# Wider padded MoE slot rows with a shorter load ring, and the ones matrices built on the chip instead of taken from the constant table

A Trainium2 kernel in raw Bass, reviewed for correctness before it was run.

## The reference

~~~python
import numpy as np
import jax
import jax.numpy as jnp
def _softmax(x, axis=-1):
    return jax.nn.softmax(x, axis=axis)
def _gelu(x):
    return jax.nn.gelu(x, approximate=True)
def _silu(x):
    return jax.nn.silu(x)
def _sigmoid(x):
    return jax.nn.sigmoid(x)
def _layernorm(x, axis=-1, eps=1e-05):
    m = jnp.mean(x, axis=axis, keepdims=True)
    v = jnp.var(x, axis=axis, keepdims=True)
    return (x - m) / jnp.sqrt(v + eps)
def _scatter_add(tgt, idx, src, axis=0):
    return tgt.at[idx].add(src)
def _segment_sum(src, seg, n):
    return jax.ops.segment_sum(src, seg, n)
kernel_name = 'mk_flamingo_gated_d1_seqx_r4_eba8a0'
def setup_inputs(seed: int=0):
    np.random.seed(seed)
    _w = jnp.asarray
    def _rec_inputs():
        import jax
        import jax.numpy as jnp
        _rk = jax.random.key(seed)
        x = -0.0005207 + 1.001 * jax.random.normal(jax.random.fold_in(_rk, 1), (2, 1024, 256), jnp.float32)
        _lenS = 1024 - jax.random.randint(jax.random.fold_in(_rk, 7), (2,), 0, max(1, 1024 // 4) + 1, jnp.int32)
        _lenS2 = 77 - jax.random.randint(jax.random.fold_in(_rk, 8), (2,), 0, max(1, 77 // 4) + 1, jnp.int32)
        _ctx_1024P = jax.random.normal(jax.random.fold_in(_rk, 11), (2, 16, 256), jnp.float32)
        _ctx_1024c = jax.random.dirichlet(jax.random.fold_in(_rk, 511), 0.3 * jnp.ones((16,), jnp.float32), (2, 77))
        _ctx_1024t = jnp.einsum('bsk,bkd->bsd', _ctx_1024c, _ctx_1024P)
        _ctx_1024t = _ctx_1024t * jax.lax.rsqrt(jnp.mean(jnp.square(_ctx_1024t)) + 1e-12) * 0.953939
        ctx_1024 = 4.13588e-05 + 0.999923 * (_ctx_1024t + 0.3 * jax.random.normal(jax.random.fold_in(_rk, 611), (2, 77, 256), jnp.float32))
        _g = jax.random.normal(jax.random.fold_in(_rk, 9001), (2, 1), jnp.float32)
        _g = jnp.sign(_g) * jnp.maximum(jnp.abs(_g), 1.0) + (_g == 0) * 1.0
        g_xattn = _g[0]
        g_ffn = _g[1]
        return (x, ctx_1024, g_xattn, g_ffn)
    x, ctx_1024, g_xattn, g_ffn = _rec_inputs()
    def _L0_xattn_setup():
        import jax, jax.numpy as jnp
        import numpy as np
        D_MODEL = 256
        N_HEADS = 16
        HEAD_DIM = D_MODEL // N_HEADS
        key = jax.random.key(seed)
        ks = jax.random.split(key, 10)
        B, Lq, Lkv = (4, 128, 512)
        s = 1.0 / np.sqrt(D_MODEL)
        return {'q': jax.random.normal(ks[0], (B, Lq, D_MODEL), jnp.float32), 'kv': jax.random.normal(ks[1], (B, Lkv, D_MODEL), jnp.float32), 'Wq': jax.random.normal(ks[2], (D_MODEL, D_MODEL), jnp.float32) * s, 'bq': jnp.zeros((D_MODEL,), jnp.float32), 'Wk': jax.random.normal(ks[3], (D_MODEL, D_MODEL), jnp.float32) * s, 'bk': jnp.zeros((D_MODEL,), jnp.float32), 'Wv': jax.random.normal(ks[4], (D_MODEL, D_MODEL), jnp.float32) * s, 'bv': jnp.zeros((D_MODEL,), jnp.float32), 'Wo': jax.random.normal(ks[5], (D_MODEL, D_MODEL), jnp.float32) * s, 'bo': jnp.zeros((D_MODEL,), jnp.float32)}
    _L0_xattn_all = _L0_xattn_setup()
    _L0_xattn_in = {k: v for k, v in _L0_xattn_all.items() if k in ('Wq', 'bq', 'Wk', 'bk', 'Wv', 'bv', 'Wo', 'bo')}
    del _L0_xattn_all
    def _L0_ffn_setup():
        import jax, jax.numpy as jnp
        import numpy as np
        D, H, E, K = (256, 256, 8, 2)
        def _moe(x, router_w, w_in, b_in, w_out, b_out):
            B, S, Dm = x.shape
            T = B * S
            x2 = x.reshape(T, Dm)
            logits = x2 @ router_w
            probs = jax.nn.softmax(logits, axis=-1)
            top_p, top_e = jax.lax.top_k(probs, K)
            flat_e = top_e.reshape(-1)
            flat_p = top_p.reshape(-1)
            tok = jnp.repeat(jnp.arange(T), K)
            order = jnp.argsort(flat_e)
            se, sp, st = (flat_e[order], flat_p[order], tok[order])
            xd = x2[st]
            N = xd.shape[0]
            h = jnp.zeros((N, H), x.dtype)
            for e in range(E):
                m = (se == e)[:, None]
                h = h + jnp.where(m, jax.nn.gelu(xd @ w_in[e] + b_in[e]), 0.0)
            y = jnp.zeros((N, Dm), x.dtype)
            for e in range(E):
                m = (se == e)[:, None]
                y = y + jnp.where(m, h @ w_out[e] + b_out[e], 0.0)
            y = y * sp[:, None]
            out = jnp.zeros((T, Dm), x.dtype).at[st].add(y)
            return out.reshape(B, S, Dm)
        key = jax.random.key(seed)
        ks = jax.random.split(key, 5)
        s = lambda k, shape, scale: jax.random.normal(k, shape, dtype=jnp.float32) * scale
        return {'input_batch': s(ks[0], (2, 128, D), 1.0), 'router_w': s(ks[1], (D, E), D ** (-0.5)), 'w_in': s(ks[2], (E, D, H), D ** (-0.5)), 'b_in': jnp.zeros((E, H), jnp.float32), 'w_out': s(ks[3], (E, H, D), H ** (-0.5)), 'b_out': jnp.zeros((E, D), jnp.float32)}
    _L0_ffn_all = _L0_ffn_setup()
    _L0_ffn_in = {k: v for k, v in _L0_ffn_all.items() if k in ('router_w', 'w_in', 'b_in', 'w_out', 'b_out')}
    del _L0_ffn_all
    return {'x': x, 'ctx_1024': ctx_1024, 'g_xattn': g_xattn, 'g_ffn': g_ffn, 'L0_xattn_Wq': _L0_xattn_in['Wq'], 'L0_xattn_bq': _L0_xattn_in['bq'], 'L0_xattn_Wk': _L0_xattn_in['Wk'], 'L0_xattn_bk': _L0_xattn_in['bk'], 'L0_xattn_Wv': _L0_xattn_in['Wv'], 'L0_xattn_bv': _L0_xattn_in['bv'], 'L0_xattn_Wo': _L0_xattn_in['Wo'], 'L0_xattn_bo': _L0_xattn_in['bo'], 'L0_ffn_router_w': _L0_ffn_in['router_w'], 'L0_ffn_w_in': _L0_ffn_in['w_in'], 'L0_ffn_b_in': _L0_ffn_in['b_in'], 'L0_ffn_w_out': _L0_ffn_in['w_out'], 'L0_ffn_b_out': _L0_ffn_in['b_out']}
def reference(x, ctx_1024, g_xattn, g_ffn, L0_xattn_Wq, L0_xattn_bq, L0_xattn_Wk, L0_xattn_bk, L0_xattn_Wv, L0_xattn_bv, L0_xattn_Wo, L0_xattn_bo, L0_ffn_router_w, L0_ffn_w_in, L0_ffn_b_in, L0_ffn_w_out, L0_ffn_b_out):
    import jax
    import jax.numpy as jnp
    def _L0_xattn_ref(q, kv, Wq, bq, Wk, bk, Wv, bv, Wo, bo):
        import jax, jax.numpy as jnp
        import numpy as np
        D_MODEL = 256
        N_HEADS = 16
        HEAD_DIM = D_MODEL // N_HEADS
        B, Lq, _ = q.shape
        Lkv = kv.shape[1]
        qh = (q @ Wq.T + bq).reshape(B, Lq, N_HEADS, HEAD_DIM)
        kh = (kv @ Wk.T + bk).reshape(B, Lkv, N_HEADS, HEAD_DIM)
        vh = (kv @ Wv.T + bv).reshape(B, Lkv, N_HEADS, HEAD_DIM)
        scale = 1.0 / np.sqrt(HEAD_DIM).astype(np.float32)
        scores = jnp.einsum('bqhd,bkhd->bhqk', qh, kh) * scale
        attn = jax.nn.softmax(scores, axis=-1)
        ctx = jnp.einsum('bhqk,bkhd->bqhd', attn, vh).reshape(B, Lq, D_MODEL)
        out = ctx @ Wo.T + bo
        return out
    def _L0_ffn_ref(input_batch, router_w, w_in, b_in, w_out, b_out):
        import jax, jax.numpy as jnp
        import numpy as np
        D, H, E, K = (256, 256, 8, 2)
        def _moe(x, router_w, w_in, b_in, w_out, b_out):
            B, S, Dm = x.shape
            T = B * S
            x2 = x.reshape(T, Dm)
            logits = x2 @ router_w
            probs = jax.nn.softmax(logits, axis=-1)
            top_p, top_e = jax.lax.top_k(probs, K)
            flat_e = top_e.reshape(-1)
            flat_p = top_p.reshape(-1)
            tok = jnp.repeat(jnp.arange(T), K)
            order = jnp.argsort(flat_e)
            se, sp, st = (flat_e[order], flat_p[order], tok[order])
            xd = x2[st]
            N = xd.shape[0]
            h = jnp.zeros((N, H), x.dtype)
            for e in range(E):
                m = (se == e)[:, None]
                h = h + jnp.where(m, jax.nn.gelu(xd @ w_in[e] + b_in[e]), 0.0)
            y = jnp.zeros((N, Dm), x.dtype)
            for e in range(E):
                m = (se == e)[:, None]
                y = y + jnp.where(m, h @ w_out[e] + b_out[e], 0.0)
            y = y * sp[:, None]
            out = jnp.zeros((T, Dm), x.dtype).at[st].add(y)
            return out.reshape(B, S, Dm)
        return _moe(input_batch, router_w, w_in, b_in, w_out, b_out)
    x = x + jnp.tanh(g_xattn[0]) * _L0_xattn_ref(_layernorm(x, axis=-1), ctx_1024, L0_xattn_Wq, L0_xattn_bq, L0_xattn_Wk, L0_xattn_bk, L0_xattn_Wv, L0_xattn_bv, L0_xattn_Wo, L0_xattn_bo)
    x = x + jnp.tanh(g_ffn[0]) * _L0_ffn_ref(_layernorm(x, axis=-1), L0_ffn_router_w, L0_ffn_w_in, L0_ffn_b_in, L0_ffn_w_out, L0_ffn_b_out)
    return x
_drawn_inputs = setup_inputs
def setup_inputs(seed=0):
    import zlib
    import numpy as np
    out = dict(_drawn_inputs(seed))
    spreads = {'L0_xattn_bq': (0.0, 0.268),
     'L0_xattn_bk': (0.0, 0.8),
     'L0_xattn_bv': (0.0, 0.1),
     'L0_xattn_bo': (0.0, 0.1),
     'L0_ffn_b_in': (0.0, 0.315),
     'L0_ffn_b_out': (0.0, 0.1)}
    factors = {}
    for name, (base, spread) in spreads.items():
        noise = np.random.default_rng([zlib.crc32(name.encode()), seed]).standard_normal(out[name].shape)
        drawn = base * np.exp(spread * noise) if base else spread * noise
        out[name] = jnp.asarray(drawn.astype(out[name].dtype))
    for name, factor in factors.items():
        out[name] = (out[name] * factor).astype(out[name].dtype)
    return out
~~~

## The kernel before

This version passed the check below.

Parts that the change does not touch are left out, as marked.

~~~python
from contextlib import ExitStack
import numpy as np
import concourse.bass as bass
from concourse import mybir
F32 = mybir.dt.float32
F32R = mybir.dt.float32r
F16 = mybir.dt.float16
I32 = mybir.dt.int32
U32 = mybir.dt.uint32
ALU = mybir.AluOpType
ACT = mybir.ActivationFunctionType
AX_X = mybir.AxisListType.X
P = 128
BATCH, SEQ, D = 2, 1024, 256
KV, NH, DH = 77, 16, 16
E, TOPK = 8, 2
TOK = BATCH * SEQ
TILES = TOK // P
BLK = 4
BLOCKS = TILES // BLK
BN = BLK * P
HH = NH // 2
HALF = HH * KV
CH = 5
CS = HALF // CH
CLEN = [CS] * (CH - 1) + [HALF - CS * (CH - 1)]
ROWS = [(0, 64), (0, 64), (0, P), (64, P), (64, P)]
UNITS = [(0, 3), (1, 4), (2,)]
ORDER = [k for unit in UNITS for k in unit]
CHEADS = [(CS * k // KV, (CS * k + CLEN[k] - 1) // KV + 1) for k in range(CH)]
MQ = 96
MH = 4
MCOLS = MQ + 2 * MH
VW = DH + 1
HT = TILES // BATCH
STAGES = [(0, 8), (8, 12), (12, 16)]
SIZE = [t1 - t0 for t0, t1 in STAGES]
GROUP = [0, 0, 1]
GT = [12, 4]
PAIRS = [GT[n] * P * TOPK for n in range(2)]
NT = [(PAIRS[n] - E) // P + E for n in range(2)]
JB = NT[0]
ALL = NT[0] + NT[1]
Q = TOPK * HT
SEGS = 3 * E
PACK = 8
WORDS = [-(-NT[n] // PACK) for n in range(2)]
LIST = WORDS[0] * PACK
XRING = 16
W = D + 1
XL = 8
HOLD = 13
YU = 5
YC_AT = JB + 9
COMBINE_AT = JB + 7
YRING = 16
EPS = 1e-5
AFTER = {
    "ranks_1": 0, "count_1": 0, "place_1": 1, "experts_1": 3, "split": 1, "project": 2, "residual": 3,
    "norm2": 5, "z2T": 6, "logits": 7, "take": 7, "exp": 7, "softmax_end": 8, "choose_0": 8, "choose_1": 9,
    "ranks": 10, "count": 10, "place": 11, "experts": 12,
}
def constants():
    p = np.arange(P)
    parts = {
        "ident": np.eye(P),
        "tri": (p[:, None] < p[None, :]),
        "mask_k": (p[:, None] // DH == np.arange(HH)[None, :]),
        "mask_v": np.stack([(CS * k + p)[:, None] // KV == np.arange(HH) for k in range(CH)], 1),
        "iota_t": np.broadcast_to(np.arange(LIST), (P, LIST)),
        "iota_e8": np.broadcast_to(np.arange(E) - E, (P, E)),
        "not_first_8": np.broadcast_to(np.arange(E * 8) % 8 != 0, (P, E * 8)),
        "not_first_4": np.broadcast_to(np.arange(E * 4) % 4 != 0, (P, E * 4)),
        "ones_s": np.ones((P, SEGS)),
        "step": np.broadcast_to(np.where(np.arange(SEGS) % E < E - 1, 1, 1 - E) * (np.arange(SEGS) < SEGS - 1),
                                (P, SEGS)),
        "bits": np.broadcast_to(float(E) ** (np.arange(LIST) % PACK), (P, LIST)),
        "out_row": p[:, None] + P * np.arange(TOPK * GT[0])[None, :],
        "ones_a": np.broadcast_to(((p == 0) | (p == 32))[:, None], (P, P)),
        "ones_b": np.broadcast_to(((p == 64) | (p == 96))[:, None], (P, P)),
        "sel": np.stack([(p[:, None] - MH * h == np.arange(HALF) // KV)
                         & (np.arange(HALF) // KV < MH)
                         | (p[:, None] - MQ - MH * h == np.arange(HALF) // KV - MH)
                         & (np.arange(HALF) // KV >= MH) for h in range(2)], 1),
    }
    place, cols, at = {}, [], 0
    for name, a in parts.items():
        a = np.asarray(a, np.float32).reshape(P, -1)
        place[name] = (at, at + a.shape[1])
        at += a.shape[1]
        cols.append(a)
    return np.ascontiguousarray(np.concatenate(cols, 1)), place
def empty_slots():
    t = np.zeros((NT[0] * P, W), np.float32)
    t[:, D] = PAIRS[0] + np.arange(NT[0] * P)
    return t
def build(nc, a, place):
    ctx = ExitStack()
    with ctx:
        early, late = ExitStack(), ExitStack()
        def sb(name, shape, dt, st=ctx):
            return st.enter_context(nc.sbuf_tensor(name, shape, dt))
        def sem(name):
            return ctx.enter_context(nc.semaphore(name))
        n_small = place["sel"][0]
        x_sb = sb("x_sb", [P, TILES, D], F32)
        cst = sb("cst", [P, n_small], F32)
        gates_in = sb("gates_in", [P, 2], F32)
        tg = sb("tg", [P, 2], F32)
        w_hi = [sb(f"w{n}_hi", [P, E * 2 * D], F32R) for n in ("in", "out")]
        w_lo = [sb(f"w{n}_lo", [P, E * 2 * D], F32R) for n in ("in", "out")]
        btab = sb("btab", [P, E * D], F32R)
        ones_a = sb("ones_a", [P, P], F32R)
        ones_b = sb("ones_b", [P, P], F32R)
        tri16 = sb("tri16", [P, 2, P], F16)
        lg = sb("lg", [P, TILES, E], F32)
# ... lines 117 to 136 left out
        ptop = sb("ptop", [P, TOPK, TILES], F32)
        dst_i = sb("dst_i", [P, ALL], U32)
        pos_u = sb("pos_u", [P, len(STAGES), Q], U32)
        ex_i = sb("ex_i", [1, WORDS[0] + WORDS[1]], I32)
# ... lines 141 to 199 left out
        ex_f = mo("ex_f", [1, LIST], F32)
        xg = mo("xg", [P, XRING, W], F32)
        xT_hi = mo("xT_hi", [P, 2, D], F32R)
        xT_lo = mo("xT_lo", [P, 2, D], F32R)
# ... lines 204 to 209 left out
        def pair(name):
            return ctx.enter_context(nc.psum_tensor(name, [P, 2, 512], F32))
# ... lines 212 to 217 left out
        slots = [nc.dram_tensor(f"slots{n}", [NT[n] * P, W], F32, kind="Internal").ap() for n in range(2)]
        y_rows = [nc.dram_tensor(f"y_rows{n}", [PAIRS[0] + NT[n] * P, D], F32, kind="Internal").ap()
# ... lines 220 to 227 left out
        s_second = [sem(f"s_second{s}") for s in range(len(STAGES))]
        pos_ready, row_ready, dst_ready = sem("pos_ready"), sem("row_ready"), sem("dst_ready")
        s_xl = [sem(f"s_xl{r}") for r in range(XL)]
        s_ys = [sem(f"s_ys{r}") for r in range(YRING)]
# ... lines 232 to 236 left out
        k_ps, kt_ready, v_ps, v_raw, v_ready, warm_ready = sem("k_ps"), sem("kt_ready"), sem("v_ps"), sem("v_raw"), sem("v_ready"), sem("warm_ready")
        kh_ready, kl_ready, k1_ready, ones_ready = sem("kh_ready"), sem("kl_ready"), sem("k1_ready"), sem("ones_ready")
        bo_ps, ob_ready, cst_ready, m_zero = sem("bo_ps"), sem("ob_ready"), sem("cst_ready"), sem("m_zero")
        bst_zero, bst_used, btab_ready, stage_used = sem("bst_zero"), sem("bst_used"), sem("btab_ready"), sem("stage_used")
# ... lines 241 to 276 left out
        def _(sp):
# ... lines 278 to 294 left out
            for g in range(2):
                sp.wait_ge(bst_zero, 1)
                if g:
                    sp.wait_ge(bst_used, 1)
                for row, name in ((0, "b_in"), (32, "b_in"), (64, "b_out"), (96, "b_out")):
                    sp.dma_start(z2a[row:row + 1, 0:BLK * D],
                                 a[name][:, g * BLK * D:(g + 1) * BLK * D]).then_inc(s_bst[g], 16)
            sp.wait_ge(wq_ready, 1)
# ... lines 303 to 316 left out
            def load_slots(j):
# ... lines 318 to 326 left out
                if j >= XL:
                    sp.wait_ge(xT_ps, j - XL + 1)
                if j >= XRING:
                    sp.wait_ge(dst_ready, j - XRING + 1)
                sp.dma_start(xg[:, j % XRING, :], slots[n][l * P:(l + 1) * P, :]).then_inc(s_xl[j % XL], 16)
            def load_outputs(n):
                for r in range(YRING):
# ... lines 334 to 350 left out
            sp.wait_ge(s_out, 16 * TILES // 2)
        @block.gpsimd
        def _(pool):
            step = [0]
            def link(ins):
                step[0] += 1
                ins.then_inc(pool_step, 1)
                pool.wait_ge(pool_step, step[0])
            def inv_std(which, n, src, done):
                pool.wait_ge(src, n + 1)
                if which or n >= 3:
                    pool.wait_ge((z_ready, z2_ready)[which], n)
                link(nc.gpsimd.tensor_scalar(veps[:, which, :], mv[:, which, :, 1], EPS, None, ALU.add))
                link(nc.gpsimd.tensor_tensor(rstd[:, which, :], veps[:, which, :], half[:], ALU.pow))
                nc.gpsimd.tensor_tensor(nb[:, which, :], nm[:, which, :], rstd[:, which, :],
                                        ALU.mult).then_inc(done, 1)
            def split_weights(u0, u1):
                for u in range(u0, u1):
                    e, which = u // 2, u % 2
                    sl = slice(e * 2 * D, (e + 1) * 2 * D)
                    pool.wait_ge(s_stage[u % 2], 16 * (u // 2 + 1))
                    link(nc.gpsimd.tensor_copy(w_hi[which][:, sl], stage[:, u % 2, :]))
                    nc.gpsimd.tensor_tensor(w_lo[which][:, sl], stage[:, u % 2, :],
                                            w_hi[which][:, sl].bitcast(F32),
                                            ALU.subtract).then_inc(stage_used, 1)
            nc.gpsimd.memset(z2a[:, 0:BLK * D], 0.0).then_inc(bst_zero, 1)
            link(nc.gpsimd.memset(half[:], -0.5))
            nc.gpsimd.memset(obias[:].bitcast(F32), 0.0).then_inc(m_zero, 1)
            nc.gpsimd.memset(m_sb[:].bitcast(F32), 0.0).then_inc(m_zero, 1)
            nc.gpsimd.memset(mx[:], 0.0).then_inc(m_zero, 1)
            def key_blocks(b, part, dst, done):
                for h in range(2):
                    nc.gpsimd.tensor_tensor(
                        dst[b][:, h, :].rearrange("p (h n) -> p h n", n=KV),
                        part[:, h, b * KV:(b + 1) * KV].unsqueeze(1).broadcast_to([P, HH, KV]),
                        c("mask_k").unsqueeze(2).broadcast_to([P, HH, KV]), ALU.mult).then_inc(done, 1)
            link(nc.gpsimd.memset(vb[:], 0.0))
            inv_std(0, 0, var1, rstd1)
            pool.wait_ge(k_ps, 2)
            nc.gpsimd.memset(mx_first, 0.0).then_inc(m_zero, 1)
            pool.wait_ge(wq_h, 1)
            nc.gpsimd.tensor_tensor(wq_lo[:].rearrange("p k n -> p (k n)"), stage[:, 0, :],
                                    wq_hi[:].rearrange("p k n -> p (k n)").bitcast(F32),
                                    ALU.subtract).then_inc(wq_ready, 1)
            pool.wait_ge(s_cst, 16)
            pool.wait_ge(kt_ready, 1)
            key_blocks(0, kT_lo, kb_lo, kl_ready)
            mask_v = c("mask_v").rearrange("p (k h) -> p k h", h=HH)
            vb5 = vb[:].rearrange("p b a k (h w) -> p b a k h w", w=VW)
            for n in range(BATCH * CH):
                b, k = n // CH, n % CH
                pool.wait_ge(v_raw, n + 1)
                h0, h1 = CHEADS[k]
                nh = h1 - h0
                nc.gpsimd.tensor_tensor(
                    vb5[0:CLEN[k], b, :, k, h0:h1, 0:DH],
                    c_sb[0:CLEN[k], n % BLK, 0:2 * nh * DH].rearrange("p (a h w) -> p a h w", a=2, w=DH),
                    mask_v[0:CLEN[k], k, h0:h1].unsqueeze(1).unsqueeze(3).broadcast_to([CLEN[k], 2, nh, DH]),
                    ALU.mult).then_inc(v_ready, 1)
                if n == 3:
                    inv_std(0, 1, var1, rstd1)
            for b in range(BATCH):
                for h in range(2):
                    last = nc.gpsimd.tensor_copy(vb5[:, b, h, :, :, DH], mask_v)
            last.then_inc(v_ready, 1)
            key_blocks(1, kT_hi, kb_hi, k1_ready)
            key_blocks(1, kT_lo, kb_lo, k1_ready)
            for g in range(2):
                pool.wait_ge(s_bst[g], 64)
                sl = slice(g * BLK * D, (g + 1) * BLK * D)
                src = z2a[:, 0:BLK * D]
                link(nc.gpsimd.tensor_copy(btab[:, sl], src))
                for row in (32, 96):
                    last = nc.gpsimd.tensor_tensor(btab[row:row + 1, sl], src[row:row + 1, :],
                                                   btab[row:row + 1, sl].bitcast(F32), ALU.subtract)
                    if row == 32:
                        link(last)
                last.then_inc(bst_used, 1)
                pool.wait_ge(bst_used, g + 1)
            split_weights(0, 2)
            inv_std(0, 2, var1, rstd1)
            split_weights(2, 12)
            inv_std(0, 3, var1, rstd1)
            split_weights(12, 14)
            inv_std(1, 0, var2, rstd2)
            split_weights(14, 2 * E)
            inv_std(1, 1, var2, rstd2)
            def number_rows(s, k, h):
                t0, n = STAGES[s][0] % HT, SIZE[s] // 2
                pool.wait_ge(z2_ready, s + 2)
                if k:
                    pool.wait_ge(s_first[s][h], 16 * n)
                row = k * GT[GROUP[s]] + (0, 8, 0)[s] + h * n
                nc.gpsimd.tensor_copy(z2[int(s > 0)][:, t0 + h * n:t0 + (h + 1) * n, D:W],
                                      c("out_row")[:, row:row + n].unsqueeze(2)).then_inc(row_ready, 1)
            def send(s, k, t):
                q, h = k * SIZE[s] + t, 2 * t // SIZE[s]
                if q == 0:
                    pool.wait_ge(pos_ready, s + 1)
                    pool.wait_ge(s_fill[GROUP[s]], 16)
                if t % (SIZE[s] // 2) == 0:
                    pool.wait_ge(row_ready, 4 * s + 2 * k + h + 1)
                pool.indirect_dma_start(
                    out=slots[GROUP[s]], out_offset=bass.IndirectOffsetOnAxis(ap=pos_u[:, s, q:q + 1], axis=0),
                    in_=z2[int(s > 0)][:, STAGES[s][0] % HT + t, :], in_offset=None,
                ).then_inc(s_second[s] if k else s_first[s][h], 16)
            def scatter(j):
                pool.wait_ge(y_ready, j + 1)
                pool.wait_ge(dst_ready, j + 1)
                pool.indirect_dma_start(
                    out=y_rows[int(j >= JB)], out_offset=bass.IndirectOffsetOnAxis(ap=dst_i[:, j:j + 1], axis=0),
                    in_=y_sb[:, j % YRING, :], in_offset=None,
                ).then_inc(s_ys[j % YRING], 16)
            def send_stage(s):
                n = SIZE[s] // 2
                number_rows(s, 0, 0)
                number_rows(s, 0, 1)
                for t in range(SIZE[s]):
                    send(s, 0, t)
                for h in range(2):
                    number_rows(s, 1, h)
                    for t in range(h * n, (h + 1) * n):
                        send(s, 1, t)
                        if s == 0 and t == 2:
                            inv_std(1, 2, var2, rstd2)
# ... lines 476 to 484 left out
        def _(act):
            act.wait_ge(s_ctx, 16)
            for k in range(2):
                for b in range(BATCH):
                    last = nc.scalar.activation(
                        ctx_rep[:, k, b, :].rearrange("p (h n) -> p h n", h=HH),
                        ctxT[:, k, b * KV:(b + 1) * KV].unsqueeze(1).broadcast_to([P, HH, KV]), ACT.Copy)
            last.then_inc(rep_ready, 1)
            act.wait_ge(s_wq, 16)
            nc.scalar.activation(wq_hi[:].rearrange("p k n -> p (k n)"), stage[:, 0, :], ACT.Copy).then_inc(wq_h, 1)
            def split_z(b):
                act.wait_ge(zT_ps, 2 * b + 2)
                if b >= 3:
                    act.wait_ge(o_ps, 2)
                for k in range(2):
                    nc.scalar.activation(zT_hi[:, k, :], pG[:, k, :], ACT.Copy).then_inc(z_hi, 1)
            def split_q(b, h):
                act.wait_ge(q_ps, 2 * b + h + 1)
# ... lines 503 to 506 left out
            def negate_max(b, h):
                act.wait_ge(mT_ps, b + 2 if b else h + 1)
                first = b == 0 and h == 0
                src = pG if first else pM
                nc.scalar.activation(m_sb[0:MCOLS, int(first), :], src[0:MCOLS, 0, :], ACT.Copy,
                                     scale=-1.0).then_inc(m_ready, 1)
            def exp(b, s):
# ... lines 514 to 521 left out
            def split_c(b):
                act.wait_ge(cT_ps, b + 1)
                act.wait_ge(q_ps, 6 if b < 2 else 2 * BLOCKS)
                nc.scalar.activation(zT_hi[:], pG[:], ACT.Copy).then_inc(c_hi, 1)
            def copy_z2(b):
                act.wait_ge(z2T_ps, b + 1)
                if b >= 1:
                    act.wait_ge(lg_ps, b)
                nc.scalar.activation(z2T[:], pL[b][:], ACT.Copy).then_inc(z2T_ready, 1)
            def scaled(which, src, dst, done):
                for i in range(BLK):
# ... lines 533 to 542 left out
                    act.wait_ge(bst_used, 2)
                    act.wait_ge(ob_ready, 1)
                elif b == 2:
                    act.wait_ge(q_ps, 2 * BLOCKS)
                    act.wait_ge(zT_ps, 2 * BLOCKS)
                scaled(1, xs(b), z2_rows(b), z2_ready)
            def router_exp(n):
                act.wait_ge(dif_ready, n + 1)
                nc.scalar.activation(tmp[:, 0:SIZE[n], :], pr[:, 0:SIZE[n], :], ACT.Exp).then_inc(e_ready, 1)
            def take_v(n):
                k = n % CH
                act.wait_ge(v_ps, n + 1)
                if n >= BLK:
                    act.wait_ge(v_ready, n - BLK + 1)
                width = 2 * (CHEADS[k][1] - CHEADS[k][0]) * DH
                nc.scalar.activation(c_sb[0:CLEN[k], n % BLK, 0:width], pV[0:CLEN[k], n % 2, 0:width],
                                     ACT.Copy).then_inc(v_raw, 1)
            act.wait_ge(s_bias, 16)
            split_z(0)
            for n in range(3):
                take_v(n)
            split_q(0, 0)
            split_q(0, 1)
            act.wait_ge(s_sel, 16)
            nc.scalar.activation(sel[:].rearrange("p h n -> p (h n)"), sel_f, ACT.Copy).then_inc(cst_ready, 1)
            for n in range(3, 2 * CH):
                take_v(n)
            act.wait_ge(m_zero, 2)
            negate_max(0, 0)
            nc.scalar.activation(tri16[:, 0, :], c("tri"), ACT.Copy)
            nc.scalar.activation(ones_a[:], c("ones_a"), ACT.Copy)
            nc.scalar.activation(ones_b[:], c("ones_b"), ACT.Copy).then_inc(ones_ready, 1)
            act.wait_ge(s_wo, 16)
            nc.scalar.activation(wo_hi[:].rearrange("p k n -> p (k n)"), stage[:, 1, :], ACT.Copy).then_inc(wo_h, 1)
            act.wait_ge(s_brow, 32)
            nc.scalar.activation(tg[:], gates_in[:], ACT.Tanh).then_inc(tg_ready, 1)
            act.wait_ge(v_ps, BATCH * CH)
            act.wait_ge(cst_ready, 1)
            for b in range(2):
                for s in range(2 * CH):
                    exp(b, s)
                    if s == 1:
                        split_z(b + 1)
                    if s == 3:
                        split_q(b + 1, 0)
                    if b == 0 and s == 4:
                        negate_max(0, 1)
                    if s == 5:
                        act.dma_start(slots[b], a["empty"][0:NT[b] * P, :]).then_inc(s_fill[b], 16)
                    if s == 6:
                        split_q(b + 1, 1)
                    if s == 6 and b == 1:
                        split_c(0)
                    if b == 0 and s == 8:
                        norm1(2)
                negate_max(b + 1, 0)
            exp(2, 0)
            exp(2, 1)
            norm1(3)
            exp(2, 2)
            exp(2, 3)
            norm2(0)
# ... lines 605 to 628 left out
            def x_high(j):
                act.wait_ge(xT_ps, j + 1)
                if j >= 2:
                    act.wait_ge(h_ps, j - 1)
                nc.scalar.activation(xT_hi[:, j % 2, :], pS[:, 0, 0:D], ACT.Copy).then_inc(x_hi, 1)
            def gelu(j):
                act.wait_ge(h_ps, j + 1)
# ... lines 636 to 639 left out
            def h_high(j):
                act.wait_ge(hT_ps, j + 1)
                if j >= 2:
                    act.wait_ge(y_ps, j - 1)
                nc.scalar.activation(hT_hi[:, j % 2, :], pS[:, 1, 0:D], ACT.Copy).then_inc(h_hi, 1)
            def take_y(j):
                act.wait_ge(y_ps, j + 1)
                if j >= YRING:
                    act.wait_ge(s_ys[j % YRING], 16 * (j // YRING))
                nc.scalar.activation(y_sb[:, j % YRING, :], pV[:, j % 2, 0:D], ACT.Copy).then_inc(y_ready, 1)
            x_high(0)
            x_high(1)
# ... lines 652 to 669 left out
        def _(dve):
# ... lines 671 to 675 left out
            def stats(which, src, done):
# ... lines 677 to 681 left out
                link(last)
                nc.vector.tensor_scalar(nm[:, which, :], mv[:, which, :, 0], -1.0, None, ALU.mult).then_inc(done, 1)
            def stats1(b):
                dve.wait_ge(s_x[b], 16)
# ... lines 686 to 719 left out
            def normalise_attention(b, h):
# ... lines 721 to 729 left out
                nc.vector.tensor_tensor(
                    c_sb[:, :, h * P:(h + 1) * P].rearrange("p t (h w) -> p t h w", w=DH),
                    v[:, :, :, 0:DH], rden[:].unsqueeze(3).broadcast_to([P, BLK, HH, DH]),
                    ALU.mult).then_inc(normed, 1)
            def split_c(b):
# ... lines 735 to 765 left out
            for h in range(2):
                nc.vector.tensor_tensor(
                    kb_hi[0][:, h, :].rearrange("p (h n) -> p h n", n=KV),
                    kT_hi[:, h, 0:KV].unsqueeze(1).broadcast_to([P, HH, KV]),
                    c("mask_k").unsqueeze(2).broadcast_to([P, HH, KV]), ALU.mult).then_inc(kh_ready, 1)
            stats1(1)
            split_q(0, 0)
# ... lines 773 to 790 left out
            def over_e(t, n):
                return t[:, 0:SIZE[n]].unsqueeze(2).broadcast_to([P, SIZE[n], E])
            def e8(n):
                return c("iota_e8").unsqueeze(1).broadcast_to([P, SIZE[n], E])
            def by_e(t, n):
                return t[:, 0:E * SIZE[n]].rearrange("p (e t) -> p e t", e=E)
# ... lines 797 to 832 left out
            def ceil_tiles(src, to):
                link(nc.vector.tensor_scalar(nt_i[:, to:to + E], src, float(P - 1), None, ALU.add))
                link(nc.vector.tensor_scalar(nt_s[:, to:to + E], nt_i[:, to:to + E], 7, None, ALU.logical_shift_right))
                link(nc.vector.tensor_copy(nt[:, to:to + E], nt_s[:, to:to + E]))
            def segments(upto):
# ... lines 838 to 840 left out
            def count_first():
                got = count(0)
                nc.vector.tensor_copy(total[:], got)
                nc.vector.tensor_copy(nt_i[:, 0:E], got)
                link(nc.vector.tensor_scalar(nt_i[:, E:2 * E], got, float(P - 1), None, ALU.add))
                link(nc.vector.tensor_scalar(nt_s[:], nt_i[:], 7, None, ALU.logical_shift_right))
                link(nc.vector.tensor_copy(nt[:], nt_s[:]))
                nc.vector.tensor_copy(seg[:, 0:E], nt[:, 0:E])
                link(nc.vector.tensor_tensor(seg[:, E:2 * E], nt[:, E:2 * E], nt[:, 0:E], ALU.subtract))
                segments(2 * E)
                nc.vector.tensor_scalar(limit[:], ends[:, 0:2 * E], float(P), None, ALU.mult)
                link(nc.vector.tensor_tensor(lead[:], starts[:, E:2 * E], nt[:, 0:E], ALU.subtract))
                link(nc.vector.scalar_tensor_tensor(out=up[:], in0=lead[:], scalar=float(P), in1=total[:],
# ... lines 854 to 864 left out
            def place_pairs(n):
# ... lines 866 to 868 left out
                if n == 1:
                    link(nc.vector.tensor_tensor(b_, up[:].unsqueeze(2).broadcast_to([P, E, s]), b_, ALU.add))
                else:
                    link(nc.vector.scalar_tensor_tensor(out=b_, in0=starts[:, 0:E].unsqueeze(2).broadcast_to([P, E, s]),
                                                        scalar=float(P), in1=b_, op0=ALU.mult, op1=ALU.add))
                if n < 2:
# ... lines 875 to 877 left out
                if n < 2:
                    over = [P, s, E]
                    link(nc.vector.tensor_tensor(g_, p_, limit[:, n * E:(n + 1) * E].unsqueeze(1).broadcast_to(over),
                                                 ALU.is_ge))
                    link(nc.vector.scalar_tensor_tensor(out=g_, in0=g_, scalar=float(P),
                                                        in1=jump[:].unsqueeze(1).broadcast_to(over),
                                                        op0=ALU.mult, op1=ALU.mult))
                    link(nc.vector.tensor_tensor(p_, p_, g_, ALU.add))
# ... lines 886 to 890 left out
            def experts(n):
# ... lines 892 to 894 left out
                l_, f_ = le[:, j0:j1, 0:segs], ex_f[:, j0:j1]
                link(nc.vector.tensor_tensor(l_, c("iota_t")[0:1, j0:j1].unsqueeze(2).broadcast_to(over),
                                             ends[0:1, 0:segs].unsqueeze(1).broadcast_to(over), ALU.is_ge))
                if n == 1:
                    link(nc.vector.tensor_tensor(l_, l_, c("step")[0:1, :].unsqueeze(1).broadcast_to(over), ALU.mult))
                link(nc.vector.tensor_reduce(f_, l_, AX_X, ALU.add))
                link(nc.vector.scalar_tensor_tensor(out=f_, in0=f_, scalar=float(E - 1),
# ... lines 902 to 939 left out
            normalise_attention(2, 0)
            take_logits(1)
            split_q(3, 0)
            dve.wait_ge(s_ps, 2 * CH * (BLOCKS // BATCH))
            softmax_start(0)
            split_q(3, 1)
            softmax_end(0)
            reduce_max(3, 0, 0)
            reduce_max(3, 0, 1)
            choose(0, 0)
            reduce_max(3, 0, 2)
            reduce_max(3, 0, 3)
            choose(0, 1)
            reduce_max(3, 1, 0)
            reduce_max(3, 1, 1)
            count_first()
            reduce_max(3, 1, 2)
            reduce_max(3, 1, 3)
            place_pairs(0)
            normalise_attention(2, 1)
            experts(0)
            split_c(2)
            residual(2)
            stats2(2)
            normalise_attention(3, 0)
            normalise_attention(3, 1)
            def x_low(j):
                dve.wait_ge(x_hi, j + 1)
                nc.vector.tensor_tensor(xT_lo[:, j % 2, :], pS[:, 0, 0:D], xT_hi[:, j % 2, :].bitcast(F32),
                                        ALU.subtract).then_inc(x_lo, 1)
                nc.vector.tensor_copy(dst_i[:, j:j + 1], xg[:, j % XRING, D:W]).then_inc(dst_ready, 1)
            def h_low(j):
                dve.wait_ge(h_hi, j + 1)
                nc.vector.tensor_tensor(hT_lo[:, j % 2, :], pS[:, 1, 0:D], hT_hi[:, j % 2, :].bitcast(F32),
                                        ALU.subtract).then_inc(h_lo, 1)
            def combine(u, k):
                if k == 0:
                    dve.wait_ge(s_yc[u], 16 * TOPK)
                else:
                    dve.wait_ge(combined, u + 1)
                for t in (2 * u, 2 * u + 1):
                    last = nc.vector.scalar_tensor_tensor(
                        out=x_sb[:, t, :], in0=y_of(k, u)[:, t - 2 * u, :], scalar=ptop[:, k, t:t + 1],
                        in1=x_sb[:, t, :], op0=ALU.mult, op1=ALU.add)
                last.then_inc((combined, out_ready)[k], 1)
            def scale_top(n):
                top = ptop[:, :, n * GT[0]:n * GT[0] + GT[n]]
                link(nc.vector.tensor_scalar(top, top, tg[:, 1:2], None, ALU.mult))
            take_logits(2)
            softmax_start(1)
            x_low(0)
            softmax_end(1)
            choose(1, 0)
            choose(1, 1)
            x_low(1)
            for j in range(ALL + 2):
                if 1 <= j <= ALL:
                    h_low(j - 1)
                if j + 2 < ALL:
                    x_low(j + 2)
                if j == AFTER["count_1"]:
# ... lines 1001 to 1036 left out
        def _(pe):
            def product(out, pairs, extra=None):
                for n, (l, r) in enumerate(pairs):
                    last = nc.tensor.matmul(out, l, r, start=(n == 0), stop=(n == len(pairs) - 1))
# ... lines 1041 to 1128 left out
                            ins.then_inc(s_ps, 1)
            def weigh(b, h, i):
                n = 2 * b + h
                if i == 0:
                    pe.wait_ge(exp_done, 2 * CH * b + CH * (h + 1))
                    if n == 0:
                        pe.wait_ge(v_ready, BATCH * CH + 1)
                        pe.wait_ge(ob_ready, 1)
                    else:
                        pe.wait_ge(normed, n)
                off = (i % 2) * 256
                product(pV[:, i // 2, off:off + HH * VW],
                        [(prob[0:CLEN[k], (h * CH + k) * BN + i * P:(h * CH + k) * BN + (i + 1) * P],
                          vb[0:CLEN[k], b // 2, h, k, :]) for k in range(CH)]).then_inc(pv_ps, 1)
            def transpose_c(b):
                pe.wait_ge(normed, 2 * (b + 1))
                if b >= 1:
                    pe.wait_ge(x1_ready, b)
                if b == 2:
                    pe.wait_ge(rank_taken, 1)
                pe.wait_ge(q_lo, 6 if b < 2 else 2 * BLOCKS)
                for k in range(2):
                    for i in range(BLK):
                        last = nc.tensor.transpose(pG[:, k, i * P:(i + 1) * P],
                                                   c_sb[:, i, k * P:(k + 1) * P], ident)
                last.then_inc(cT_ps, 1)
            def project(b):
                pe.wait_ge(c_lo, b + 1)
                if b == 0:
                    pe.wait_ge(ob_ready, 1)
                    pe.wait_ge(ones_ready, 1)
                for i in range(BLK):
                    t = slice(i * P, (i + 1) * P)
                    last = product(pG[:, i // 2, (i % 2) * D:(i % 2 + 1) * D],
                                   [(z[:, k, t], w[:, k, :]) for k in range(2) for z, w in
                                    ((zq_hi, wo_hi), (zq_hi, wo_lo), (zq_lo, wo_hi))]
                                   + [(ones_a[:], obias[:])])
                last.then_inc(o_ps, 1)
            def transpose_z2(b):
                pe.wait_ge(z2_ready, b + 1)
                if b == 0:
                    pe.wait_ge(m_ready, 4)
                elif b == 1:
                    pe.wait_ge(lg_ready, 1)
                elif b == 2:
                    pe.wait_ge(m_ready, BLOCKS + 1)
                else:
                    pe.wait_ge(x1_ready, 4)
                for k in range(2):
                    for i in range(BLK):
                        last = nc.tensor.transpose(pL[b][:, k, i * P:(i + 1) * P],
                                                   z2_rows(b)[:, i, k * P:(k + 1) * P], ident)
                last.then_inc(z2T_ps, 1)
            def logits(b):
                pe.wait_ge(z2T_ready, b + 1)
                if b == 0:
                    pe.wait_ge(s_rw, 16)
                for i in range(BLK):
                    last = product(pL[b][:, 0, i * E:(i + 1) * E],
                                   [(z2T[:, k, i * P:(i + 1) * P], rw[:, k, :]) for k in range(2)])
                last.then_inc(lg_ps, 1)
# ... lines 1190 to 1326 left out
            def transpose_x(j):
# ... lines 1328 to 1332 left out
                for k in range(2):
                    last = nc.tensor.transpose(pS[:, 0, k * P:(k + 1) * P],
                                               xg[:, j % XRING, k * P:(k + 1) * P], ident)
                last.then_inc(xT_ps, 1)
            def layer(out, hi, lo, w, e, ones):
                pairs = [(ones[:], btab[:, bass.ds(e * D, D)])]
                for k in range(2):
                    w_h = w_hi[w][:, bass.ds(e * 2 * D + k * D, D)]
# ... lines 1341 to 1344 left out
            def first(j, e):
# ... lines 1346 to 1350 left out
                layer(pM[:, j % 2, 0:D], xT_hi[:, j % 2, :], xT_lo[:, j % 2, :], 0, e,
                      ones_a).then_inc(h_ps, 1)
            def transpose_h(j):
                pe.wait_ge(h_ready, j + 1)
# ... lines 1355 to 1360 left out
            def second(j, e):
# ... lines 1362 to 1368 left out
                layer(pV[:, j % 2, 0:D], hT_hi[:, j % 2, :], hT_lo[:, j % 2, :], 1, e,
                      ones_b).then_inc(y_ps, 1)
            pe.wait_ge(stage_used, 2 * E)
            pe.wait_ge(bst_used, 2)
# ... lines 1373 to 1403 left out
def kernel(**inputs):
    import concourse.bacc as _bacc
    from concourse.bass_utils import run_bass_kernel_spmd as _run
    def rows(name, *shape):
        return np.ascontiguousarray(np.asarray(inputs[name]).reshape(shape))
    def turned(name):
        return np.ascontiguousarray(np.asarray(inputs[name]).T)
    const, place = constants()
    g = [np.asarray(inputs[n]).reshape(1, 1) for n in ("g_xattn", "g_ffn")]
    arrays = {
# ... lines 1414 to 1420 left out
        "gates": np.ascontiguousarray(np.tile(np.concatenate(g, 1), (P, 1))),
# ... lines 1422 to 1427 left out
    aps = {n: nc.dram_tensor(f"in_{n}", v.shape, mybir.dt.from_np(v.dtype), kind="ExternalInput").ap()
           for n, v in arrays.items()}
    aps["out"] = nc.dram_tensor("out_0", (TOK, D), F32, kind="ExternalOutput").ap()
# ... lines 1431 to 1434 left out
~~~

## The change

Each row of the expert slot tables grows from 257 to 272 floats, so that rows sent, filled and loaded are a multiple of 64 bytes. The destination number fills the 16 tail columns and only the first is read. To pay for the wider rows in SBUF, the load ring drops from 16 to 15 slots. The two ones matrices leave the constant table and are made by GpSimd memsets.

~~~diff
--- before.py
+++ after.py
@@ -45,10 +45,10 @@
 SEGS = 3 * E
 PACK = 8
 WORDS = [-(-NT[n] // PACK) for n in range(2)]
 LIST = WORDS[0] * PACK
-XRING = 16
-W = D + 1
+XRING = 15
+W = D + 16
 XL = 8
 HOLD = 13
 YU = 5
 YC_AT = JB + 9
@@ -75,10 +75,8 @@
         "step": np.broadcast_to(np.where(np.arange(SEGS) % E < E - 1, 1, 1 - E) * (np.arange(SEGS) < SEGS - 1),
                                 (P, SEGS)),
         "bits": np.broadcast_to(float(E) ** (np.arange(LIST) % PACK), (P, LIST)),
         "out_row": p[:, None] + P * np.arange(TOPK * GT[0])[None, :],
-        "ones_a": np.broadcast_to(((p == 0) | (p == 32))[:, None], (P, P)),
-        "ones_b": np.broadcast_to(((p == 64) | (p == 96))[:, None], (P, P)),
         "sel": np.stack([(p[:, None] - MH * h == np.arange(HALF) // KV)
                          & (np.arange(HALF) // KV < MH)
                          | (p[:, None] - MQ - MH * h == np.arange(HALF) // KV - MH)
                          & (np.arange(HALF) // KV >= MH) for h in range(2)], 1),
@@ -427,8 +425,13 @@
                         link(last)
                 last.then_inc(bst_used, 1)
                 pool.wait_ge(bst_used, g + 1)
             split_weights(0, 2)
+            nc.gpsimd.memset(ones_a[:].bitcast(F32), 0.0)
+            link(nc.gpsimd.memset(ones_b[:].bitcast(F32), 0.0))
+            for ones, row in ((ones_a, 0), (ones_a, 32), (ones_b, 64), (ones_b, 96)):
+                nc.gpsimd.memset(ones[row:row + 1, :].bitcast(F32), 1.0).then_inc(ones_ready, 1)
+            pool.wait_ge(ones_ready, 4)
             inv_std(0, 2, var1, rstd1)
             split_weights(2, 12)
             inv_std(0, 3, var1, rstd1)
             split_weights(12, 14)
@@ -441,9 +444,9 @@
                 if k:
                     pool.wait_ge(s_first[s][h], 16 * n)
                 row = k * GT[GROUP[s]] + (0, 8, 0)[s] + h * n
                 nc.gpsimd.tensor_copy(z2[int(s > 0)][:, t0 + h * n:t0 + (h + 1) * n, D:W],
-                                      c("out_row")[:, row:row + n].unsqueeze(2)).then_inc(row_ready, 1)
+                                      c("out_row")[:, row:row + n].unsqueeze(2).broadcast_to([P, n, W - D])).then_inc(row_ready, 1)
             def send(s, k, t):
                 q, h = k * SIZE[s] + t, 2 * t // SIZE[s]
                 if q == 0:
                     pool.wait_ge(pos_ready, s + 1)
@@ -569,10 +572,8 @@
                 take_v(n)
             act.wait_ge(m_zero, 2)
             negate_max(0, 0)
             nc.scalar.activation(tri16[:, 0, :], c("tri"), ACT.Copy)
-            nc.scalar.activation(ones_a[:], c("ones_a"), ACT.Copy)
-            nc.scalar.activation(ones_b[:], c("ones_b"), ACT.Copy).then_inc(ones_ready, 1)
             act.wait_ge(s_wo, 16)
             nc.scalar.activation(wo_hi[:].rearrange("p k n -> p (k n)"), stage[:, 1, :], ACT.Copy).then_inc(wo_h, 1)
             act.wait_ge(s_brow, 32)
             nc.scalar.activation(tg[:], gates_in[:], ACT.Tanh).then_inc(tg_ready, 1)
@@ -966,9 +967,9 @@
             def x_low(j):
                 dve.wait_ge(x_hi, j + 1)
                 nc.vector.tensor_tensor(xT_lo[:, j % 2, :], pS[:, 0, 0:D], xT_hi[:, j % 2, :].bitcast(F32),
                                         ALU.subtract).then_inc(x_lo, 1)
-                nc.vector.tensor_copy(dst_i[:, j:j + 1], xg[:, j % XRING, D:W]).then_inc(dst_ready, 1)
+                nc.vector.tensor_copy(dst_i[:, j:j + 1], xg[:, j % XRING, D:D + 1]).then_inc(dst_ready, 1)
             def h_low(j):
                 dve.wait_ge(h_hi, j + 1)
                 nc.vector.tensor_tensor(hT_lo[:, j % 2, :], pS[:, 1, 0:D], hT_hi[:, j % 2, :].bitcast(F32),
                                         ALU.subtract).then_inc(h_lo, 1)
@@ -1155,9 +1156,9 @@
             def project(b):
                 pe.wait_ge(c_lo, b + 1)
                 if b == 0:
                     pe.wait_ge(ob_ready, 1)
-                    pe.wait_ge(ones_ready, 1)
+                    pe.wait_ge(ones_ready, 4)
                 for i in range(BLK):
                     t = slice(i * P, (i + 1) * P)
                     last = product(pG[:, i // 2, (i % 2) * D:(i % 2 + 1) * D],
                                    [(z[:, k, t], w[:, k, :]) for k in range(2) for z, w in
~~~

## The check

The check is the build for the chip, then a run in the instruction-level simulator with its race detector on. The run must end, and the outputs must be finite and agree with the reference within bounds. The ways it can end:

A. it passes
B. a data race: two accesses to the same memory (SBUF, PSUM or DRAM) that nothing orders, a PSUM bank conflict among them
C. a semaphore race: a wait that different increments can meet, or an increment or clear that is not ordered with a wait and can change what the wait sees
D. deadlock or hang: instructions wait on each other for ever, whether the build finds the cycle, the simulator stops, or the run times out
E. NaN or inf turns up in an output or on the way
F. wrong values: finite, but they differ from the reference by more than the check allows
G. a read of memory that was never written or still holds another tile's data, or an access out of bounds
H. the build refuses the kernel: no space, an operand or instruction that the hardware rules do not allow, or a check of the builder such as low-precision accumulation
I. the chip stops the program with an error

## The review, before the run

**Row width.** `slots`, `xg` and `empty_slots()` all take their width from `W`. The fill writes every column of every slot row: zeros, with the spare destination in column `D`. A sent row is `z2[...][:, t, :]`, so its 16 tail columns must be initialised. `number_rows` writes `D:W` from a `[P, n, 1]` source broadcast to `[P, n, 16]`, so all of them are. `scaled` has filled `0:D` first, which `z2_ready, s + 2` orders. The rewrite for `k = 1` still waits `s_first[s][h], 16 * n`. The reader is narrowed to `D:D + 1`, matching the `[P, 1]` destination in `dst_i`.

**Ring of 15.** The visible accesses to `xg` use `j % XRING`. Load 15 overwrites slot 0. It waits `xT_ps >= 8`, so tile 0 has been transposed, and `dst_ready >= 1`, so the DVE has read tile 0's destination. In general `j - XRING + 1` counts exactly the previous owner of the slot. `s_xl` is indexed by `XL = 8`, and load j waits until tile j-8 was transposed, so two loads never share a semaphore in flight. The `xT_ps` wait is the tighter one, so the shorter ring adds no cycle.

**Space per partition.** Each of the two `z2` buffers grows by 8·15·4 = 480 bytes, if both hold `HT` rows of `W`. `xg` goes from 16448 to 16320 bytes, saving 128. `cst` loses 256 columns, saving 1024. The net is 192 bytes less. The long-lived part does not grow, so the early set fits too.

**Ones matrices.** Row values are as before: 0 and 32 for `ones_a`, 64 and 96 for `ones_b`. The zeroing of `ones_a` carries no increment, but the next memset is linked and Pool completes in order. The `vb5` copies already rely on this, because only the last of four increments `v_ready`. Four row memsets give `ones_ready` = 4, and both PE and Pool wait for 4. Starts at 0, 32, 64 and 96 are legal. A memset through `.bitcast(F32)` of a matmul operand already exists for `obias` and `m_sb`, and 1.0 is exact.

**Lost publication of `tri16`.** The ACT copy into `tri16[:, 0, :]` has no increment and was covered by the removed `ones_b` copy. Later ACT increments now cover it. `wo_h` and `tg_ready` follow in ACT order, and every `exp` follows too. `weigh` waits `exp_done` before `project(0)`, and `project(0)` comes before any rank product. PE is therefore still ordered after the copy.

**Deadlock.** `project(0)` now needs Pool past `split_weights(0, 2)`. It already did: ACT's `split_c(0)` comes after `norm1(2)`, which needs the reciprocal deviation from `inv_std(0, 2)`, and that is later still on Pool. The new memsets wait for nothing else.

**Views over `z2a` and `z2b`.** Staging uses `z2a[:, 0:BLK * D]`, 1024 of now 2176 elements. The first block of rows now spans 1088 elements instead of 1028. `norm2(0)` waits `bst_used, 2` and `ob_ready`, while `norm2(2)` waits all of `q_ps` and `zT_ps`. Both blocks already crossed element 1024, so those waits should cover what lies just past it.

**Least trust.** The late allocations sit over the released early ones. With 1088-byte slots, loads 0 to 7 cover 8704 bytes instead of 8224, and the tensors after `xg` move too. If an early tensor still in use lies in that strip, only omitted waits in `load_slots` could protect it. `x_high(0)` itself waits `xT_ps`, which puts it after PE's preceding attention work. A second, smaller doubt is a builder check on float32r operands whose only writers are plain F32 memsets. `obias` and `m_sb` contain such regions but also have other writers.

**Numerics.** No value that enters a product changes.

Chances: A 77%, B 8%, C 2%, D 2%, E 1%, F 3%, G 2%, H 4%, I 1%.

Forecast: A

## The result

The version passed the check. It also gave the right result on a Trainium2 chip.

## An earlier try

An earlier version of this change read memory that it had not written, or went out of bounds:

~~~text
RuntimeError: Attempt to read data for sbuf tensor z2a (id: 38) accessed memory that's partially uninitialized
~~~

From that version to this one:

~~~diff
--- before.py
+++ after.py
@@ -438,20 +438,20 @@
             inv_std(1, 0, var2, rstd2)
             split_weights(14, 2 * E)
             inv_std(1, 1, var2, rstd2)
             def number_rows(s, k, h):
                 t0, n = STAGES[s][0] % HT, SIZE[s] // 2
                 pool.wait_ge(z2_ready, s + 2)
                 if k:
                     pool.wait_ge(s_first[s][h], 16 * n)
                 row = k * GT[GROUP[s]] + (0, 8, 0)[s] + h * n
-                nc.gpsimd.tensor_copy(z2[int(s > 0)][:, t0 + h * n:t0 + (h + 1) * n, D:D + 1],
-                                      c("out_row")[:, row:row + n].unsqueeze(2)).then_inc(row_ready, 1)
+                nc.gpsimd.tensor_copy(z2[int(s > 0)][:, t0 + h * n:t0 + (h + 1) * n, D:W],
+                                      c("out_row")[:, row:row + n].unsqueeze(2).broadcast_to([P, n, W - D])).then_inc(row_ready, 1)
             def send(s, k, t):
                 q, h = k * SIZE[s] + t, 2 * t // SIZE[s]
                 if q == 0:
                     pool.wait_ge(pos_ready, s + 1)
                     pool.wait_ge(s_fill[GROUP[s]], 16)
                 if t % (SIZE[s] // 2) == 0:
                     pool.wait_ge(row_ready, 4 * s + 2 * k + h + 1)
                 pool.indirect_dma_start(
                     out=slots[GROUP[s]], out_offset=bass.IndirectOffsetOnAxis(ap=pos_u[:, s, q:q + 1], axis=0),
~~~

## Which parts matter

Each of these was run through the same check:

- the change without its part at lines 431 to 431 (from `inv_std(0, 2, var1, rstd1)`) of the kernel before: deadlocked ("DeadlockException: Deadlock detected! / simulate(): machine quiescent with 46 timeline(s) still parked — deadlock: /   core 0 I-113: parked on SemWait { wait: SyncWait { sync_type: semaphore, id: 207, ant_name: Some("s_ps"), wait_mode: sem_ge_imm, wait_value: Some(40), wait_reg: None }, receive_overhead_ns: 0 }")
- the change without its part at lines 445 to 445 (from `c("out_row")[:, row:row + n].unsqueeze(2)).then_inc(row_ready, 1)`) of the kernel before: was refused by the build ("AssertionError: tensor_copy free size mismatch: AP[0] has 64 elements per partition, AP[1] has 4 elements per partition /   line 350, in build: @block.gpsimd /   line 479, in _: send_stage(0)")
- the change without its part at lines 970 to 1159 (from `nc.vector.tensor_copy(dst_i[:, j:j + 1], xg[:, j % XRING, D:W]).then_i`) of the kernel before: was refused by the build ("AssertionError: tensor_copy free size mismatch: AP[0] has 1 elements per partition, AP[1] has 16 elements per partition /   line 1432, in kernel: build(nc, aps, place) /   line 670, in build: @block.vector")

## Why

**The tail columns of a sent row.** With `W = D + 16`, `send` reads `z2[int(s > 0)][:, STAGES[s][0] % HT + t, :]`, a whole row of 272 elements. `number_rows` therefore has to write `D:W`, and it does so with `.broadcast_to([P, n, W - D])`. The earlier try is the slip itself: it wrote only `D:D + 1`, and the simulator stopped with "sbuf tensor z2a (id: 38) accessed memory that's partially uninitialized". Fifteen of the sixteen tail columns had no proper writer there.

Widening the destination alone is not enough. Without the broadcast the build refused the copy with 64 against 4 elements: four tiles times sixteen columns, against four numbers.

The rewrite for the second choice still waits `s_first[s][h], 16 * n`. All of that half's first-choice sends have then finished reading the whole row, so the wider write needs no new wait.

**The reader of the number.** `dst_i[:, j:j + 1]` takes one element, so the source became `D:D + 1`. With that part left out the build refused 1 against 16. The same part carries the change of PE's wait from 1 to 4, so this refusal says nothing about that wait. A wait of 1 could by itself be met by the first of the four memsets; `project(0)` would then rest on the indirect path through `c_lo` and `inv_std(0, 2, ...)`, which stands after Pool's own wait for 4 (not run).

**The ones matrices.** Two memsets zero them. The second is passed to `link`, so Pool waits for it. Four row memsets at 0, 32, 64 and 96 then each add 1 to `ones_ready`. Both waits ask for 4, which only all four can reach.

**Where the memsets stand.** In code order on Pool they come after `split_weights(0, 2)` and before `inv_std(0, 2, var1, rstd1)`. On PE, `project(0)` waits `c_lo` and then `ones_ready, 4`. ACT's `split_c(0)` comes after `norm1(2)`, which by the names needs Pool's `inv_std(0, 2, ...)`. So `project(0)` already depended on Pool getting past this point, and no cycle is added.

With the memsets left out, no line shown raises `ones_ready`, and the run deadlocked. The tool names a waiter on `s_ps` at 40, which equals `2 * CH * BLOCKS`, all the score products of four blocks. It is one of 46 parked timelines. That PE stands in `project(0)` and holds up the later score products is an inference.

**The ring of 15.** Load, transpose and `x_low` all index `j % XRING`. Load 15 reuses slot 0 and waits `xT_ps` at 8 and `dst_ready` at 1. Both readers of the old tile are then done. The load semaphores use `XL`, which did not change. A literal 16 left in one index would have asked for slot 15, past the end of the ring (not run).

**`tri16`.** Its ACT copy has no increment and used to be covered by the one on `ones_b`. Later ACT increments, `exp_done` among them, now cover it. The reading lines are left out; the race detector raised nothing.

**What is not settled.** No run isolates the shorter ring or the removed constants, so whether 16 slots would still have fitted is unknown. The shifted addresses of the late tensors are supported only by the runs of the whole version, in the simulator and on the chip.

## On a chip

The page "GPSIMD Engine Reference" of the Trainium skill says that consecutive Pool instructions are no barrier between cores. By the code, each row memset stands after Pool's wait for the linked zeroing memset, so it does not depend on how the cores order consecutive instructions. The result states that the chip gave the right values; how many runs or input draws that covers is not shown.

## The review in hindsight

The forecast of A was right. The deciding step was to take the full-row read in `send` first and ask who writes every column: "its 16 tail columns must be initialised", followed by the broadcast copy over `D:W`. The earlier try failed at exactly this place.

The deadlock paragraph also held. It did not stop at counting four increments; it showed that `project(0)` already needed Pool past `split_weights(0, 2)`. The deadlock of the run without the memsets fits PE's wait having no other source, though the tool message names a wait on `s_ps`.

One step is argued too briefly: "Pool completes in order". The skill says the cores are not held to each other between instructions. The conclusion stands for a narrower reason. Each core takes its instructions in order, and the linked memset completes only when all eight cores have finished it, so the unlinked one before it is done as well.

The place named as least trusted, the strip where late tensors lie over early ones, raised nothing in the run. It rests on lines left out above, so keeping some chance for a race there was reasonable.

## What to carry to other kernels

When a row is padded, list every instruction that moves the whole row and check that each padding column has a writer, even if nobody uses its value; the earlier try here failed on columns that were only carried along. Check the narrow readers and the source shapes in the same pass, since two left-out parts were refused by the build for element counts. When a producer moves to another engine, count the new increments against every wait, and check that the waiter already depended on that point of the new engine's program.
